# A change to a kernel

A Trainium2 kernel in raw Bass. Each change is traced through the code before it is run; then its result is given, and at the end why.

## The inputs

From the reference program:

~~~python
kernel_name = 'mk_gnn_resnorm_d4_gnn_r16_14e615'
~~~

The reference program's inputs, by name, type and shape:

~~~text
x: float32 [3125, 128]
src: int32 [53125]
dst: int32 [53125]
edge_attr_64: float32 [53125, 64]
edge_type_4: int32 [53125]
edge_weight: float32 [53125]
node_type_3: int32 [3125]
L0_gnn_W_R: float32 [4, 256, 128]
L0_gnn_b_R: float32 [4, 128]
L0_gnn_W_Q: float32 [4, 128, 128]
L0_gnn_b_Q: float32 [4, 128]
L0_gnn_W_K: float32 [4, 128, 128]
L0_gnn_b_K: float32 [4, 128]
L0_gnn_W_V: float32 [4, 128, 128]
L0_gnn_b_V: float32 [4, 128]
L0_gnn_a_w: float32 [256, 1]
L0_gnn_a_b: float32 [1]
L1_gnn_W1: float32 [320, 128]
L1_gnn_b1: float32 [128]
L1_gnn_W2: float32 [128, 128]
L1_gnn_b2: float32 [128]
L1_gnn_Wn: float32 [128, 128]
L1_gnn_bn: float32 [128]
L1_gnn_gamma: float32 [128]
L1_gnn_beta: float32 [128]
L2_gnn_global_context: float32 [64]
L2_gnn_Wk: float32 [3, 128, 128]
L2_gnn_Wq: float32 [3, 128, 128]
L2_gnn_Wv: float32 [3, 128, 128]
L2_gnn_rel_att: float32 [8, 16, 16]
L2_gnn_rel_msg: float32 [8, 16, 16]
L2_gnn_rel_pri: float32 [8]
L2_gnn_Wa: float32 [3, 128, 128]
L2_gnn_skip: float32 [3]
L2_gnn_ln_g: float32 [128]
L2_gnn_ln_b: float32 [128]
L2_gnn_film_w: float32 [64, 256]
L2_gnn_film_b: float32 [256]
~~~

## The kernel

This version passes the check below. Parts that the changes do not touch are left out, as marked.

~~~python
from contextlib import ExitStack
import concourse.bass as bass
from concourse import mybir
from concourse.alu_op_type import AluOpType as ALU
ACT = mybir.ActivationFunctionType
AX = mybir.AxisListType
F32 = mybir.dt.float32
I32 = mybir.dt.int32
P = 128
N = 3125
D = 128
E = 53125
J = 4
GE = J * P
Q = -(-E // GE)
T = Q * J
R = 4
H, DH = 8, 16
NT = 3
REL = 64
CTX = 64
K4 = 4
NGRP = -(-(N + 1 + P) // GE)
NP = NGRP * GE
WIN = 32
# ... lines 26 to 28 left out
BUCKET = 64
NB = -(-(N + 1) // BUCKET)
U = 4
KN = 5
GN = KN * P
NG = -(-N // GN)
CH = 13
NCH = Q // CH
RING = 2 * CH
NODES = NG * GN
REACH = 64
NEAR = 16
NEAR_KEYS = NEAR * R
# ... lines 42 to 44 left out
READY = [E // N * GN * (g + 1) // GE + 1 for g in range(NG - 1)] + [Q - 1]
SAFE = [E // N * GN * (g + 1) // GE - 3 for g in range(NG - 1)] + [Q - 1]
def build(nc, x, src, dst, edge_attr_64, edge_type_4, edge_weight, node_type_3,
# ... lines 48 to 65 left out
    near_row = dram("group_offsets", [Q, GE])
# ... lines 67 to 72 left out
    def sb(name, shape, dt=F32):
        return top.enter_context(nc.sbuf_tensor(name, shape, dt))
    ident = sb("ident", [P, P])
# ... lines 76 to 82 left out
    through = sb("through", [H, Q + 2])
    wide = sb("wide", [1, 6], I32)
    lane = sb("lane", [P, P // WIN])
# ... lines 86 to 94 left out
    def lay_out(src_t, w_t, near_t, part_t):
        with ExitStack() as ctx:
            def tmp(name, shape, dt=F32):
                return ctx.enter_context(nc.sbuf_tensor(name, shape, dt))
            def sem(name):
                return ctx.enter_context(nc.semaphore(name))
# ... lines 101 to 276 left out
                    def turn(n, frm):
                        for j in range(J):
                            mm = pe.transpose(ps[n][:, j, :], frm[:, j * P:(j + 1) * P], ident[0:Q, 0:Q])
                        mm.then_inc(turned, 1)
# ... lines 281 to 306 left out
    def scope(ctx, tag, slots=2):
        taken = []
        def sem(name):
            taken.append(nc.alloc_semaphore(f"{tag}_{name}"))
            return taken[-1]
# ... lines 312 to 315 left out
        return (lambda name, shape, dt=F32: ctx.enter_context(nc.sbuf_tensor(f"{tag}_{name}", shape, dt)),
                lambda name, shape: ctx.enter_context(nc.psum_tensor(f"{tag}_{name}", shape, F32)),
# ... lines 318 to 357 left out
    def hold(eng, semaphore, count):
        if not (isinstance(count, int) and count <= 0):
            eng.wait_ge(semaphore, count)
    def node_rows(table, g):
        return table[g * GN:(g + 1) * GN, :].rearrange("(a k) f -> a (k f)", k=KN)
    def of_nodes(sums, g, k, step=1, r=0):
        first = (g * GN + k) * step + r
        return sums[:, first:first + (P - 1) * KN * step + 1:KN * step]
# ... lines 366 to 444 left out
                    def turn(g):
                        pe.wait_ge(x_in[g % 2], 16 * (g // 2 + 1))
                        hold(pe, xt_ready, g)
                        for k in range(KN):
                            mm = pe.transpose(ps_x[:, k, :], xg[:, g % 2, k, :], ident[:, :])
                        mm.then_inc(turned, 1)
                    def project(g):
                        pe.wait_ge(xt_ready, g + 1)
                        for k in range(KN):
                            at = KN * g + k
                            hold(pe, up_out, at - 1)
                            pe.matmul(ps_up[at % 2][:, :], xt[:, g % 2, k, :], w_up[:, :, :].rearrange("f r g -> f (r g)"), start=True, stop=True).then_inc(up_mm, 1)
                            hold(pe, low_out, at - 1)
                            pe.matmul(ps_low[at % 2][:, :], xt[:, g % 2, k, :], w_low[:, :, :].rearrange("f r g -> f (r g)"), start=True, stop=True).then_inc(low_mm, 1)
# ... lines 459 to 468 left out
                    def copy_x(g):
                        act.wait_ge(turned, g + 1)
                        hold(act, low_mm, KN * (g - 1))
                        act.copy(xt[:, g % 2, :, :], ps_x[:, 0:KN, :]).then_inc(xt_ready, 1)
# ... lines 473 to 521 left out
    def rel_layer(u_cols, agg, share, parts):
        with ExitStack() as ctx:
            tmp, psum, sem, pair = scope(ctx, "e0")
            GS, SLOTS, WS, KS, SS, AHEAD = 6, CH + 8, 3, 2, 2, CH + 8
# ... lines 526 to 569 left out
            turned, xt_ready, tab_mm, rows_out, stored = (sem(n) for n in ("turned", "xt_ready", "tab_mm", "rows_out", "stored"))
            JOIN, PARTS, N_WEIGHTS = 15, 13, 3 + J
            pairs = [(0, 2), (2, 4), (4, KN)]
            flat = lambda a: a.rearrange("r q n -> r (q n)")
            spread_made, expanded, joined, shaped, scaled, reduced = (sem(n) for n in
# ... lines 575 to 577 left out
            node_marked, marked, distant, parted_keys, summed, added, shared, parted, tiles_told = (sem(n) for n in
# ... lines 579 to 642 left out
            def pe_program(pe, nw, early):
# ... lines 644 to 717 left out
                def turn(g):
                    pe.wait_ge(normed, g + 1)
                    for k in range(KN):
                        mm = pe.transpose(tiles_n[:, k, :], x_sb[:, g, k, :], ident[:, :])
                    mm.then_inc(turned, 1)
# ... lines 723 to 755 left out
            def act_program(act, nw, early):
# ... lines 757 to 764 left out
                def mark_nodes(p, w):
# ... lines 766 to 768 left out
                    for j in range(J):
                        far = act.activation(distance[:, j, 0:n], marked_by, ACT.Abs, bias=tile_part_t[:, p * J + j:p * J + j + 1], scale=-1.0)
# ... lines 771 to 811 left out
                def copy_x(g):
                    act.wait_ge(turned, g + 1)
                    act.wait_ge(elu, g + 1)
                    act.copy(xt[:, :, :], tiles_n).then_inc(xt_ready, 1)
                def table_rows(g, n):
                    a, b = pairs[n]
                    if n == 0:
                        hold(act, stored, 32 * g)
                    act.wait_ge(tab_mm, 3 * g + n + 1)
                    act.copy(rows[:, :, a:b, :].rearrange("p h k f -> p k h f"),
                             ps_n[:, n % 2, 0:(b - a) * 2 * D].rearrange("p (k h f) -> p k h f", h=2, f=D)).then_inc(rows_out, 1)
# ... lines 823 to 862 left out
            def dve_program(dve, nw, early):
# ... lines 864 to 875 left out
                def mark(p, w):
                    c, i = divmod(p, CH)
                    at = nw * p + w
                    hold(dve, summed, at - 1)
                    dve.wait_ge(node_marked, at + 1)
                    dve.wait_ge(attn_ready, c + 1)
                    dve.tensor_tensor(typed[:, at % 2, :, :, :], onehot[:, at % 2, :, :].unsqueeze(3).to_broadcast([P, J, TCOLS, R]),
                                      attn[:, c % 2, i, :, :].unsqueeze(2).to_broadcast([P, J, TCOLS, R]), ALU.mult).then_inc(marked, 1)
# ... lines 884 to 1001 left out
                def join_scale(g):
# ... lines 1003 to 1016 left out
                    for n in range(2):
                        a = n * (GN // 2)
                        hot = dve.tensor_scalar(at_node[:, a:a + GN // 2], iota[0:Q, 0:GN // 2], float(g * GN + a), first_s[:, 0:1], ALU.add, ALU.is_equal)
# ... lines 1020 to 1041 left out
                dve.tensor_reduce(of_tile[:, :], ident[0:J * R, 0:J * R].rearrange("p (j r) -> p j r", r=R), AX.X, ALU.add).then_inc(tiles_told, 1)
# ... lines 1043 to 1048 left out
                if nw > 1:
                    dve.memset(onehot[:, :, :, :], 0.0).then_inc(cleared, 1)
                    dve.wait_ge(cleared, 1)
                for t, g, part in turns(early):
# ... lines 1053 to 1065 left out
                    if nw == 1 and 0 <= p + 1 < Q:
                        mark(p + 1, 0)
# ... lines 1068 to 1103 left out
                def _(dve):
                    tiles_and_spread(dve, lambda nw, early: dve_program(dve, nw, early))
# ... lines 1106 to 1130 stand in the diff
            att, msg, pri = tmp("att", [P, H, DH]), tmp("msg", [P, H, DH]), tmp("pri", [P, H])
            zeros = tmp("zeros", [P, D])
            types, mask = tmp("types", [P, NG, KN], I32), tmp("mask", [P, NT, NG * KN])
            r1, y, z, v, y2 = (tmp(n, [P, 2, KN, D]) for n in ("r1", "y", "z", "v", "y2"))
            masked, xt = tmp("masked", [P, 2, KN, NT, D]), tmp("xt", [P, 2, NT, D])
            rows, q_rows = tmp("rows", [P, 2, KN, 2 * D]), tmp("q_rows", [P, 2, KN, D])
            stats, mean_var = tmp("stats", [P, 2, KN, 6]), tmp("mean_var", [P, 2, KN, 2])
# ... lines 1138 to 1144 stand in the diff
            stat2, aggr2, eps2, rooted2, flipped2, normed2, masked_made = (sem(n) for n in
                ("stat2", "aggr2", "eps2", "rooted2", "flipped2", "normed2", "masked_made"))
            x_turned, xt_ready, tab_mm, kv_out, q_out, pads_st = (sem(n) for n in ("x_turned", "xt_ready", "tab_mm", "kv_out", "q_out", "pads_st"))
            stored = pair("stored")
            below_made, shifted_down, by_edge_in = sem("below_made"), sem("shifted_down"), sem("by_edge_in")
            N_WEIGHTS = 9 + 2 * H
            wide_b = lambda a: a[:, :].unsqueeze(1).to_broadcast([P, KN, D])
# ... lines 1152 to 1161 stand in the diff
                    hold(pool, h_mm, q - GS + 1)
                    pool.nop(nofuse=True)
                    for j in range(J):
                        pool.indirect_dma_start(gathered[:, q % GS, j, :], None, msg_table,
                                                bass.IndirectOffsetOnAxis(ap=src_idx[:, q * J + j:q * J + j + 1], axis=0)).then_inc(src_in[q % GS], 16)
            def sync_program(sp, nw, early):
# ... lines 1168 to 1182 stand in the diff
                        sp.dma_start(lhs[0:REACH, at % WS, :], msg_window[bass.ds(base + w * REACH, REACH), :]).then_inc(win_in[at % WS], 16)
                def store(g):
# ... lines 1185 to 1191 left out
                sp.wait_ge(cleared, 4)
                for s in range(WS):
                    sp.dma_start(lhs[REACH:REACH + REL, s, :], L1_gnn_W1[2 * D:, :]).then_inc(weights_in, 16)
                sp.dma_start(w2[:, :], L1_gnn_W2).then_inc(weights_in, 16)
                sp.dma_start(b1[:, :], L1_gnn_b1.rearrange("(f a) -> f a", a=1)).then_inc(weights_in, 16)
# ... lines 1197 to 1203 stand in the diff
                    if t < Q:
                        load(t)
                    if t == 2:
                        sp.dma_start(wn[:, :], L1_gnn_Wn).then_inc(node_weights_in, 16)
                        for to, frm in ((bn, L1_gnn_bn), (gamma, L1_gnn_gamma), (beta, L1_gnn_beta)):
# ... lines 1209 to 1219 left out
                    store(late[t])
                sp.wait_ge(pads_st, 16 * 4)
# ... lines 1222 to 1267 stand in the diff
                    for n, w in enumerate((wk, wv)):
                        hold(pe, w_out, n)
                        for t in range(NT):
                            mm = pe.transpose(ps_x[:, t, :], w[:, t, :], ident[:, :])
                        mm.then_inc(w_mm, 1)
                    pe.wait_ge(w_out, 2)
                    pe.wait_ge(ready, 2)
                    for t in range(NT):
                        hold(pe, w_out, 2 + t)
                        pe.matmul(ps_r[:, 0:D], wkt[:, 0, t, :], att[:, :, :].rearrange("c h o -> c (h o)"), start=True, stop=True)
                        pe.matmul(ps_r[:, D:2 * D], wkt[:, 1, t, :], msg[:, :, :].rearrange("c h o -> c (h o)"), start=True, stop=True).then_inc(w_mm, 1)
# ... lines 1279 to 1286 stand in the diff
                    pe.wait_ge(masked_made, g + 1)
                    pe.wait_ge(w_out, 2 + NT)
                    hold(pe, xt_ready, at)
                    for t in range(NT):
                        mm = pe.transpose(ps_x[:, t, :], masked[:, g % 2, k, t, :], ident[:, :])
                    mm.then_inc(x_turned, 1)
                def project(at):
                    pe.wait_ge(xt_ready, at + 1)
                    hold(pe, q_out, at)
                    for t in range(NT):
                        mm = pe.matmul(ps_r[:, 0:C], xt[:, at % 2, t, :], w_all[:, t, :], start=(t == 0), stop=(t == NT - 1))
                    mm.then_inc(tab_mm, 1)
# ... lines 1299 to 1315 stand in the diff
                    if t == 6:
# ... lines 1317 to 1343 stand in the diff
                        act.copy(wkt[:, n, :, :], ps_x[:, 0:NT, :]).then_inc(w_out, 1)
                    act.wait_ge(node_weights_in, 16 * N_WEIGHTS)
                    for t in range(NT):
                        act.wait_ge(w_mm, 3 + t)
                        act.copy(w_all[:, t, 0:2 * D], ps_r[:, 0:2 * D]).then_inc(w_out, 1)
                def first_root(g):
                    act.wait_ge(eps, g + 1)
                    hold(act, flipped, g - 1)
                    act.activation(root[:, g % 2, :], var_eps[:, g % 2, :], ACT.Sqrt).then_inc(rooted, 1)
                def second_root(g):
                    act.wait_ge(eps2, g + 1)
                    hold(act, flipped2, g - 1)
                    act.activation(root2[:, g % 2, :], var_eps2[:, g % 2, :], ACT.Sqrt).then_inc(rooted2, 1)
                def copy_x(at):
                    act.wait_ge(x_turned, at + 1)
                    hold(act, tab_mm, at - 1)
                    act.copy(xt[:, at % 2, :, :], ps_x[:, 0:NT, :]).then_inc(xt_ready, 1)
                def table_rows(at):
                    g, k = divmod(at, KN)
                    if k == 0:
                        hold(act, stored[g % 2], 32 * (g // 2))
                    act.wait_ge(tab_mm, at + 1)
                    act.copy(rows[:, g % 2, k, :], ps_r[:, 0:2 * D]).then_inc(kv_out, 1)
# ... lines 1367 to 1407 stand in the diff
                        at = nw * q + w
# ... lines 1409 to 1415 stand in the diff
                                      accum_out=below[:, n:n + 1]).then_inc(below_made, 1)
                def weights():
                    dve.wait_ge(node_weights_in, 16 * N_WEIGHTS)
                    dve.tensor_scalar(pri[:, :], pri[:, :], DH ** -0.5, None, ALU.mult).then_inc(ready, 1)
                    for t in range(NT):
                        dve.tensor_scalar(mask[:, t, :], types[:, :, :].rearrange("p g k -> p (g k)"), float(t), None, ALU.is_equal).then_inc(masks, 1)
                    dve.wait_ge(ready, 1)
                    dve.tensor_tensor(att[:, :, :], att[:, :, :], pri[:, :].unsqueeze(2).to_broadcast([P, H, DH]), ALU.mult).then_inc(ready, 1)
# ... lines 1424 to 1432 stand in the diff
                                                 op0=ALU.max, op1=ALU.add).then_inc(summed, 1)
                        dve.wait_ge(summed, g + 1)
                        stats_of(dve, y[:, s, :, :], stats[:, s, :, :], mean_var[:, s, :, :], var_eps[:, s, :], stat, aggr, eps, g + 1)
                def norm(g):
# ... lines 1437 to 1445 left out
                    dve.tensor_tensor(r1[:, s, :, :], z[:, s, :, :], wide_b(gamma), ALU.mult).then_inc(scaled, 1)
                    dve.wait_ge(scaled, 2 * g + 2)
                    dve.tensor_tensor(y2[:, s, :, :], r1[:, s, :, :], v[:, s, :, :], ALU.add).then_inc(again, 1)
                    dve.wait_ge(again, g + 1)
                    stats_of(dve, y2[:, s, :, :], stats2[:, s, :, :], mean_var2[:, s, :, :], var_eps2[:, s, :], stat2, aggr2, eps2, g + 1)
                def norm_again(g):
# ... lines 1452 to 1460 left out
                    for k in range(KN):
                        for t in range(NT):
                            mk = dve.tensor_scalar(masked[:, s, k, t, :], x_sb[:, g, k, :], mask[:, t, g * KN + k:g * KN + k + 1], None, ALU.mult)
                    mk.then_inc(masked_made, 1)
                dve.memset(agg1[:, :], 0.0).then_inc(cleared, 1)
                dve.memset(att[:, :, :], 0.0).then_inc(cleared, 1)
                dve.memset(msg[:, :, :], 0.0).then_inc(cleared, 1)
                dve.memset(zeros[:, :], 0.0).then_inc(cleared, 1)
                dve.tensor_scalar(steps_down[:, :], iota[:, :], -1.0, None, ALU.mult).then_inc(cleared, 1)
                dve.tensor_scalar(bounds[:, :], iota[:, 0:NB], float(BUCKET), None, ALU.mult).then_inc(cleared, 1)
                dve.wait_ge(cleared, 6)
# ... lines 1472 to 1488 stand in the diff
                    if t == 6:
                        weights()
# ... lines 1491 to 1494 left out
                        dve.tensor_copy(bucket[:, :], bucket_i[:, :]).then_inc(shifted_down, 1)
                    if t in range(FIRST_BOUND, FIRST_BOUND + NB):
# ... lines 1497 to 1507 stand in the diff
                def _(pool):
# ... lines 1509 to 1521 left out
    def head_and_rows(agg2, parts, below, bucket, first_bucket, bucket_base):
        with ExitStack() as ctx:
            tmp, psum, sem, pair = scope(ctx, "e2")
            ROWS = CH * H
            RING, WS = 24, 3
            SIZES = [CH] * NCH
            PARTS = len(SIZES)
            AT = [sum(SIZES[:c]) for c in range(PARTS + 1)]
            SOFT_AT = [AT[c + 1] for c in range(PARTS)]
            NODE_STEPS = 17
            chunk_of = [(c, i) for c in range(PARTS) for i in range(SIZES[c])]
            kv = tmp("kv", [P, RING, J, 2 * D])
            offsets, window = tmp("offsets", [P, WS, GE]), tmp("window", [P, WS, D])
            spread = tmp("spread", [P, 2, GE])
# ... lines 1536 to 1543 left out
            onehot, weighted = tmp("onehot", [P, 2, J, REACH + 2]), tmp("weighted", [P, 2, J, D])
# ... lines 1545 to 1551 left out
            wa = tmp("wa", [P, NT, D])
            gain, own, shift = tmp("gain", [P, D]), tmp("own", [P, D]), tmp("shift", [P, D])
            context = tmp("context", [CTX, 1])
            skip, alpha = tmp("skip", [P, NT]), tmp("alpha", [P, NT])
# ... lines 1556 to 1562 left out
            TU, RS, PIECE = 2 * J, 6, 4
            minus_after, renew = tmp("minus_after", [P, P]), tmp("renew", [P, NB, TU])
            inside, tally = tmp("inside", [P, 2, NB, TU]), tmp("tally", [P, 2, NB, TU])
            carry, picked = tmp("carry", [P, 2, NB]), tmp("picked", [P, NB, TU])
# ... lines 1567 to 1582 left out
            ps_a = [psum(f"ps_a{s}", [P, 512]) for s in range(2)]
# ... lines 1584 to 1587 left out
            ps_n = [psum(f"ps_n{s}", [P, 512]) for s in range(2)]
            cleared, set_up = sem("cleared"), sem("set_up")
# ... lines 1590 to 1595 left out
            distant, spread_made, expanded, taken, reduced, weighed, marked, marked_far, summed, parted, added = (sem(n) for n in
# ... lines 1597 to 1602 left out
            weights_in, pre, sig, film_mm, h_mm, kept, blended, stat, aggr, eps, rooted, flipped, shaped = (sem(n) for n in
# ... lines 1604 to 1606 left out
            SOFT, JOIN, N_WEIGHTS, SET_UP = 9, 16, 8, 4
# ... lines 1608 to 1719 left out
            def pe_program(pe, nw, gw, early):
# ... lines 1721 to 1814 left out
                for t, ps, g, part in turns(early):
# ... lines 1816 to 1827 left out
                    turn = count_of(t, early)
# ... lines 1829 to 1844 left out
            def act_program(act, nw, gw, early):
# ... lines 1846 to 1855 left out
                def mark(p):
                    hold(act, summed, nw * (p - 1))
                    for j in range(J):
                        far = act.activation(onehot[:, p % 2, j, :], marks[:, :], ACT.Abs, bias=part_t[:, p * J + j:p * J + j + 1], scale=-1.0)
                    far.then_inc(apart_made, 1)
                    act.wait_ge(apart_made, p + 1)
                    act.activation(onehot[:, p % 2, :, :], onehot[:, p % 2, :, :], ACT.Relu, bias=1.0, scale=-1.0).then_inc(marked, 1)
# ... lines 1863 to 1877 left out
                def first_root(g):
                    act.wait_ge(eps, g + 1)
                    hold(act, flipped, g)
                    act.activation(root[:, :], var_eps[:, :], ACT.Sqrt).then_inc(rooted, 1)
                def second_root(g):
                    act.wait_ge(eps2, g + 1)
                    hold(act, flipped2, g)
                    act.activation(root2[:, :], var_eps2[:, :], ACT.Sqrt).then_inc(rooted2, 1)
# ... lines 1886 to 1913 left out
            def dve_program(dve, nw, gw, early):
# ... lines 1915 to 1921 left out
                def mark(u):
# ... lines 1923 to 1946 left out
                def base_piece(b):
                    n, side = divmod(b, 2)
# ... lines 1949 to 2069 left out
                def join_shares(g):
# ... lines 2071 to 2087 left out
                    for n in range(2):
                        a = n * (GN // 2)
                        hot = dve.tensor_scalar(at_node[:, a:a + GN // 2], iota[0:Q, 0:GN // 2], float(g * GN + a), first_s[:, 0:1], ALU.add, ALU.is_equal)
# ... lines 2091 to 2192 left out
                for t, ps, g, part in turns(early):
# ... lines 2194 to 2200 left out
                    turn = count_of(t, early)
# ... lines 2202 to 2249 left out
                    turn = count_of(t - 1, early)
# ... lines 2251 to 2268 left out
    def last_nodes(first_bucket, bucket_base):
        with ExitStack() as ctx:
            tmp, psum, sem, pair = scope(ctx, "n3")
            RS, HS, SIDE = 3, 4, 2 * BUCKET
            PER = 4
# ... lines 2274 to 2277 left out
            bias, y, z = (tmp(n, [P, 2, KN, D]) for n in ("bias", "y", "z"))
            stats, mean_var = tmp("stats", [P, 2, KN, 6]), tmp("mean_var", [P, 2, KN, 2])
            var_eps, root, inverse = (tmp(n, [P, 2, KN]) for n in ("var_eps", "root", "inverse"))
            ps_a = [psum(f"ps_a{s}", [P, SIDE]) for s in range(2)]
            ps_n = [psum(f"ps_n{s}", [P, 8, D]) for s in range(2)]
            rows_in = pair("rows_in", RS)
            cleared, moved, shifted, marked, distant, marked_a, summed, added, n_mm, own_made, mixed, stat, aggr, eps, rooted, flipped, normed = (sem(n) for n in
# ... lines 2285 to 2322 left out
            def pe_program(pe, nw, early):
# ... lines 2324 to 2335 left out
                def update(g):
                    pe.wait_ge(added, nw * (min(READY[g], Q - 1) + 1))
                    hold(pe, mixed, g - 1)
                    for k in range(KN):
                        mm = pe.matmul(ps_n[g % 2][:, k, :], of_nodes(sums, g, k), ident[:, :], start=True, stop=True)
                    mm.then_inc(n_mm, 1)
# ... lines 2342 to 2346 left out
            def act_program(act, nw, early):
                def mark(q):
# ... lines 2349 to 2352 left out
                    for j in range(J):
                        far = act.activation(distance[:, j, :], iota[:, 0:SIDE], ACT.Abs, bias=apart[:, c % 2, q % PER, j:j + 1], scale=-1.0)
# ... lines 2355 to 2358 left out
                def own(g):
                    hold(act, mixed, g - 1)
                    act.mul(bias[:, g % 2, :, :], x_sb[:, g, :, :], 1.25).then_inc(own_made, 1)
                def first_root(g):
                    act.wait_ge(eps, g + 1)
                    hold(act, flipped, g - 1)
                    act.activation(root[:, g % 2, :], var_eps[:, g % 2, :], ACT.Sqrt).then_inc(rooted, 1)
# ... lines 2366 to 2372 left out
            def dve_program(dve, nw, early):
# ... lines 2374 to 2378 left out
                def mark(q, w):
                    at = nw * q + w
                    c = q // PER
                    dve.wait_ge(shifted, c + 1)
                    hold(dve, summed, at - HS + 1)
                    dve.tensor_tensor(onehot[:, at % HS, :, :], iota[:, 0:SIDE].unsqueeze(1).to_broadcast([P, J, SIDE]),
                                      apart[:, c % 2, q % PER, :].unsqueeze(2).to_broadcast([P, J, SIDE]), ALU.is_equal).then_inc(marked, 1)
                def add(q, w, base):
                    at = nw * q + w
                    to = bass.ds(base + w * SIDE, SIDE)
                    dve.wait_ge(summed, at + 1)
                    hold(dve, added, at)
                    dve.tensor_tensor(sums[:, to], sums[:, to], ps_a[at % 2][:, :], ALU.add).then_inc(added, 1)
# ... lines 2392 to 2394 left out
                def mix(g):
# ... lines 2396 to 2398 left out
                    dve.scalar_tensor_tensor(out=y[:, s, :, :], in0=ps_n[s][:, 0:KN, :], scalar=0.75,
                                             in1=bias[:, s, :, :], op0=ALU.mult, op1=ALU.add).then_inc(mixed, 1)
                    dve.wait_ge(mixed, g + 1)
# ... lines 2402 to 2411 left out
                dve.memset(sums[:, :], 0.0).then_inc(cleared, 1)
                dve.wait_ge(cleared, 1)
# ... lines 2414 to 2417 left out
                for t, g, part in turns(early):
                    if nw > 1 and t < Q:
# ... lines 2420 to 2422 left out
                        for w in range(nw):
                            if w:
                                dve.wait_ge(marked, nw * t + w)
                                dve.tensor_scalar(apart[:, t // PER % 2, t % PER, :], apart[:, t // PER % 2, t % PER, :], float(SIDE), None, ALU.subtract).then_inc(moved, 1)
# ... lines 2427 to 2429 left out
                    if nw == 1 and t + 2 < Q:
                        if (t + 2) % PER == 0:
                            shift((t + 2) // PER)
                        if not by_scalar(t + 2, nw):
                            mark(t + 2, 0)
# ... lines 2435 to 2453 left out
    with ExitStack() as layer0:
# ... lines 2455 to 2458 left out
        with ExitStack() as front:
            by_edge = [front.enter_context(nc.sbuf_tensor(f"first_{n}", [P, T], F32)) for n in ("src_t", "w_t", "minus_near_t", "part_t")]
# ... lines 2461 to 2463 left out
    src_t, w_t, near_t, part_t = (sb(n, [P, T]) for n in ("src_t", "w_t", "minus_near_t", "part_t"))
# ... lines 2465 to 2467 left out
    agg1 = layer1.enter_context(nc.sbuf_tensor("agg1", [P, NODES + GE], F32))
    messages(agg1, below, tile_part_t)
# ... lines 2470 to 2477 left out
def kernel(**inputs):
    import numpy as np
    import concourse.bacc as bacc
    from concourse.bass_utils import run_bass_kernel_spmd
# ... lines 2482 to 2488 stand in the diff
    build(nc, **args)
    result = run_bass_kernel_spmd(nc, [arrays], core_ids=[0])
    return result.results[0]["out_0_dram"]
~~~

## The check

Each version is built for the chip and then run in the instruction-level simulator with its race detector on. The run must end, and the outputs must be finite and agree with the reference within bounds. A version can fail by a data race, a semaphore race, a deadlock, NaN or inf, wrong values, a read of memory that it has not written, or a refusal by the build. The simulator fills memory that was never written with NaN and refuses most reads of bytes that still belong to an earlier tile.

## Change 1, to the kernel above

~~~diff
--- before.py
+++ after.py
@@ -1106,25 +1106,29 @@
     def messages(agg1, below, bucket):
         with ExitStack() as ctx:
             tmp, psum, sem, pair = scope(ctx, "e1")
-            GS, WS, HS = 6, 4, 6
+            GS, WS, HS, KS, AS, MS, PM, SS = 8, 4, 8, 3, 2, 3, 2, 2
             C = 3 * D
             PASSES = GE // REACH
             FIRST_BOUND = 12
+            L_MARK, L_HIDE, L_SEND, L_BIAS, L_RELU, L_COLLECT, L_ADD = 2, 1, 2, 3, 3, 4, 5
+            UPDATE, FIRST_ROOT, NORM, SECOND_ROOT, AGAIN, TURN = (0, 2), 5, 6, 7, 8, 9
+            PARTS = TURN + 2 * (KN - 1) + 5
             w2 = tmp("w2", [P, D])
             b1, b2 = tmp("b1", [P, 1]), tmp("b2", [P, D])
             gathered = tmp("gathered", [P, GS, J, D])
-            mixed = tmp("mixed", [P, HS, J, REACH + REL])
+            picks = tmp("picks", [P, HS, J, REACH])
             bounds, lower, bucket_i = tmp("bounds", [P, NB]), tmp("lower", [P, 2, T]), tmp("bucket_i", [P, T], I32)
             hot, steps_down = tmp("hot", [P, PASSES - 1, J, REACH]), tmp("steps_down", [P, GE])
-            lhs, rhs = tmp("lhs", [P, WS, D]), tmp("rhs", [P, 2, GE])
-            hidden, shifted, message = (tmp(n, [P, 2, J, D]) for n in ("hidden", "shifted", "message"))
-            ps_t, ps_m, ps_a = psum("ps_t", [P, J, P]), psum("ps_m", [P, J, D]), psum("ps_a", [P, REACH])
-            ps_h = [psum(f"ps_h{s}", [P, J, D]) for s in range(2)]
+            lhs, rhs = tmp("lhs", [P, WS, D]), tmp("rhs", [P, HS, GE])
+            offsets, far = tmp("offsets", [REACH, KS, GE]), tmp("far", [REACH, GE])
+            hidden = tmp("hidden", [P, AS, J, D])
+            shifted, message = (tmp(n, [P, MS, J, D]) for n in ("shifted", "message"))
+            ps_h = [psum(f"ps_h{s}", [P, J, D]) for s in range(AS)]
+            ps_m = [psum(f"ps_m{s}", [P, J, D]) for s in range(PM)]
             weights_in, win_in, attr_in, src_in = sem("weights_in"), pair("win_in", WS), pair("attr_in", HS), pair("src_in", GS)
-            cleared, tail_in, marked, turned, copied, sides_mm, h_mm, h_out, m_mm, biased, m_out, a_mm, added = (sem(n) for n in
-                ("cleared", "tail_in", "marked", "turned", "copied", "sides_mm", "h_mm", "h_out", "m_mm", "biased", "m_out", "a_mm", "added"))
-            full = (E - (Q - 1) * GE) // P
-            rest = E - (Q - 1) * GE - full * P
+            near_in = pair("near_in", KS)
+            cleared, marked, spread_made, sides_mm, h_mm, h_out, m_mm, biased, m_out, a_mm, added = (sem(n) for n in
+                ("cleared", "marked", "spread_made", "sides_mm", "h_mm", "h_out", "m_mm", "biased", "m_out", "a_mm", "added"))
             wn, bn, gamma, beta = tmp("wn", [P, D]), tmp("bn", [P, D]), tmp("gamma", [P, D]), tmp("beta", [P, D])
             wk, wv, wkt = tmp("wk", [P, NT, D]), tmp("wv", [P, NT, D]), tmp("wkt", [P, 2, NT, D])
             w_all = tmp("w_all", [P, NT, C])
@@ -1138,7 +1142,8 @@
             var_eps, root, inverse = (tmp(n, [P, 2, KN]) for n in ("var_eps", "root", "inverse"))
             stats2, mean_var2 = tmp("stats2", [P, 2, KN, 6]), tmp("mean_var2", [P, 2, KN, 2])
             var_eps2, root2, inverse2 = (tmp(n, [P, 2, KN]) for n in ("var_eps2", "root2", "inverse2"))
-            ps_n, ps_x, ps_r = psum("ps_n", [P, K4, D]), psum("ps_x", [P, K4, D]), psum("ps_r", [P, 512])
+            ps_x, ps_r = psum("ps_x", [P, K4, D]), psum("ps_r", [P, 512])
+            ps_a = [psum(f"ps_a{s}", [P, REACH]) for s in range(SS)]
             node_weights_in, ready, w_mm, w_out, masks, n_mm, n_out, summed, stat, aggr, eps, rooted, flipped, normed, scaled, again = (sem(n) for n in
                 ("node_weights_in", "ready", "w_mm", "w_out", "masks", "n_mm", "n_out", "summed", "stat", "aggr", "eps", "rooted", "flipped", "normed",
                  "scaled", "again"))
@@ -1152,10 +1157,10 @@
             def turns(early):
                 steps, at = {}, -1
                 for g in range(NG):
-                    at = max(READY[g] + 5 if early and g < NG - 1 else Q + 4, at + 1)
-                    for part in range(KN + 8):
+                    at = max(READY[g] + L_ADD + 1 if early and g < NG - 1 else Q + L_ADD, at + 1)
+                    for part in range(PARTS):
                         steps[at + part] = (g, part)
-                    at += KN + 7
+                    at += PARTS - 1
                 return [(t, *steps.get(t, (None, None))) for t in range(at + 1)]
             def pool_program(pool):
                 for q in range(Q):
@@ -1168,15 +1173,10 @@
                 def load(q):
                     base = group_base_of(sp.engine, q)
                     hold(sp, sides_mm, nw * (q - HS + 1))
-                    hold(sp, a_mm, nw * (q - HS + 1))
-                    s = q % HS
-                    if q < Q - 1:
-                        sp.dma_start(mixed[:, s, :, REACH:REACH + REL], edge_attr_64[q * GE:(q + 1) * GE, :].rearrange("(j p) f -> p j f", p=P)).then_inc(attr_in[s], 16)
-                    else:
-                        sp.dma_start(mixed[0:rest, s, full, REACH:REACH + REL], edge_attr_64[E - rest:E, :]).then_inc(tail_in, 16)
-                        sp.wait_ge(tail_in, 16)
-                        sp.dma_start(mixed[:, s, 0:full, REACH:REACH + REL],
-                                     edge_attr_64[q * GE:q * GE + full * P, :].rearrange("(j p) f -> p j f", p=P)).then_inc(attr_in[s], 16)
+                    hold(sp, spread_made, nw * (q - KS + 1))
+                    sp.dma_start(offsets[:, q % KS, :], near_row[q:q + 1, :].broadcast_to([REACH, GE])).then_inc(near_in[q % KS], 16)
+                    n = min(GE, E - q * GE)
+                    sp.dma_start(rhs[REACH:REACH + REL, q % HS, 0:n], edge_attr_64[:, q * GE:q * GE + n]).then_inc(attr_in[q % HS], 16)
                     for w in range(nw):
                         at = nw * q + w
                         hold(sp, sides_mm, at - WS + 1)
@@ -1197,7 +1197,7 @@
                 sp.dma_start(b2[:, :], across(L1_gnn_b2, D)).then_inc(weights_in, 16)
                 late = {}
                 for t, g, part in turns(early):
-                    if part == KN + 7:
+                    if part == PARTS - 1:
                         late[t + 5] = g
                     if t in late:
                         store(late.pop(t))
@@ -1222,46 +1222,35 @@
                 sp.wait_ge(stored[0], 32 * (-(-NG // 2)))
                 sp.wait_ge(stored[1], 32 * (NG // 2))
             def pe_program(pe, nw, early):
-                def sides(q):
-                    s, s2 = q % HS, q % 2
-                    pe.wait_ge(attr_in[s], 16 * (q // HS + 1))
-                    pe.wait_ge(marked, q + 1)
-                    hold(pe, h_out, q - 1)
-                    for w in range(nw):
-                        at = nw * q + w
-                        hold(pe, copied, at)
-                        for j in range(J):
-                            if w == 0:
-                                mm = pe.transpose(ps_t[:, j, :], mixed[:, s, j, :], ident[:, :])
-                            else:
-                                mm = pe.transpose(ps_t[0:REACH, j, :], hot[:, w - 1, j, :], ident[:, :])
-                        mm.then_inc(turned, 1)
-                        if nw > 1:
-                            first_layer(q, w)
                 def first_layer(q, w):
                     at = nw * q + w
-                    k = P if w == 0 else REACH
+                    k, side = (P, rhs[:, q % HS, :]) if w == 0 else (REACH, far[:, :])
+                    if w == 0:
+                        pe.wait_ge(attr_in[q % HS], 16 * (q // HS + 1))
+                        hold(pe, h_out, q - AS + 1)
                     pe.wait_ge(win_in[at % WS], 16 * (at // WS + 1))
-                    pe.wait_ge(copied, at + 1)
-                    pe.matmul(ps_h[q % 2][:, :, :], lhs[0:k, at % WS, :], rhs[0:k, at % 2, :], start=(w == 0), stop=False, skip_group_check=True).then_inc(sides_mm, 1)
+                    pe.wait_ge(spread_made, at + 1)
+                    pe.matmul(ps_h[q % AS][:, :, :], lhs[0:k, at % WS, :], side, start=(w == 0), stop=False, skip_group_check=True).then_inc(sides_mm, 1)
                 def own(q):
                     pe.wait_ge(src_in[q % GS], 16 * J * (q // GS + 1))
                     for j in range(J):
-                        mm = pe.matmul(ps_h[q % 2][:, j, :], gathered[:, q % GS, j, :], ident[:, :], start=False, stop=True, skip_group_check=True)
+                        mm = pe.matmul(ps_h[q % AS][:, j, :], gathered[:, q % GS, j, :], ident[:, :], start=False, stop=True, skip_group_check=True)
                     mm.then_inc(h_mm, 1)
                 def send(q):
                     pe.wait_ge(h_out, q + 1)
-                    hold(pe, biased, q)
+                    hold(pe, biased, q - PM + 1)
                     for j in range(J):
-                        mm = pe.matmul(ps_m[:, j, :], hidden[:, q % 2, j, :], w2[:, :], start=True, stop=True)
+                        mm = pe.matmul(ps_m[q % PM][:, j, :], hidden[:, q % AS, j, :], w2[:, :], start=True, stop=True)
                     mm.then_inc(m_mm, 1)
                 def collect(q):
                     pe.wait_ge(m_out, q + 1)
+                    pe.wait_ge(marked, q + 1)
                     for w in range(nw):
-                        hold(pe, added, nw * q + w)
+                        at = nw * q + w
+                        hold(pe, added, at - SS + 1)
                         for j in range(J):
-                            picked = mixed[:, q % HS, j, 0:REACH] if w == 0 else hot[:, w - 1, j, :]
-                            mm = pe.matmul(ps_a[:, :], message[:, q % 2, j, :], picked, start=(j == 0), stop=(j == J - 1))
+                            picked = picks[:, q % HS, j, :] if w == 0 else hot[:, w - 1, j, :]
+                            mm = pe.matmul(ps_a[at % SS][:, :], message[:, q % MS, j, :], picked, start=(j == 0), stop=(j == J - 1))
                         mm.then_inc(a_mm, 1)
                 def weights():
                     pe.wait_ge(node_weights_in, 16 * N_WEIGHTS)
@@ -1279,8 +1268,11 @@
                 def update(g, half):
                     pe.wait_ge(added, nw * (min(READY[g], Q - 1) + 1))
                     hold(pe, n_out, 2 * g + half)
-                    for k in range(K4 * half, KN if half else K4):
-                        mm = pe.matmul(ps_n[:, k % K4, :], of_nodes(agg1, g, k), wn[:, :], start=True, stop=True)
+                    hold(pe, xt_ready, KN * g)
+                    if g == 0:
+                        pe.wait_ge(w_out, 2)
+                    for k in range(NT * half, KN if half else NT):
+                        mm = pe.matmul(ps_x[:, k % NT, :], of_nodes(agg1, g, k), wn[:, :], start=True, stop=True)
                     mm.then_inc(n_mm, 1)
                 def turn(at):
                     g, k = divmod(at, KN)
@@ -1299,17 +1291,16 @@
                 pe.wait_ge(weights_in, 16 * (WS + 3))
                 for t, g, part in turns(early):
                     if nw == 1:
-                        if 0 <= t - 1 < Q:
-                            first_layer(t - 1, 0)
-                            own(t - 1)
                         if t < Q:
-                            sides(t)
-                        if 0 <= t - 2 < Q:
-                            send(t - 2)
-                        if 0 <= t - 3 < Q:
-                            collect(t - 3)
+                            first_layer(t, 0)
+                            own(t)
+                        if 0 <= t - L_SEND < Q:
+                            send(t - L_SEND)
+                        if 0 <= t - L_COLLECT < Q:
+                            collect(t - L_COLLECT)
                     elif t < Q:
-                        sides(t)
+                        for w in range(nw):
+                            first_layer(t, w)
                         own(t)
                         send(t)
                         collect(t)
@@ -1317,27 +1308,22 @@
                         weights()
                     if g is None:
                         continue
-                    if part < 2:
-                        update(g, part)
-                    if 6 <= part < KN + 6:
-                        turn(KN * g + part - 6)
-                    if 7 <= part < KN + 7:
-                        project(KN * g + part - 7)
+                    if part in UPDATE:
+                        update(g, UPDATE.index(part))
+                    k, odd = divmod(part - TURN, 2)
+                    if odd == 0 and 1 <= k <= KN:
+                        project(KN * g + k - 1)
+                    if odd == 0 and 0 <= k < KN:
+                        turn(KN * g + k)
             def act_program(act, nw, early):
-                def copy(q, w):
-                    at = nw * q + w
-                    k = P if w == 0 else REACH
-                    act.wait_ge(turned, at + 1)
-                    hold(act, sides_mm, at - 1)
-                    act.copy(rhs[0:k, at % 2, :], ps_t[0:k, :, :].rearrange("k j e -> k (j e)")).then_inc(copied, 1)
                 def hide(q):
                     act.wait_ge(h_mm, q + 1)
-                    hold(act, m_mm, q - 1)
-                    act.activation(hidden[:, q % 2, :, :], ps_h[q % 2][:, :, :], ACT.Relu, bias=b1[:, 0:1]).then_inc(h_out, 1)
+                    hold(act, m_mm, q - AS + 1)
+                    act.activation(hidden[:, q % AS, :, :], ps_h[q % AS][:, :, :], ACT.Relu, bias=b1[:, 0:1]).then_inc(h_out, 1)
                 def send(q):
                     act.wait_ge(biased, q + 1)
-                    hold(act, a_mm, nw * (q - 1))
-                    act.activation(message[:, q % 2, :, :], shifted[:, q % 2, :, :], ACT.Relu).then_inc(m_out, 1)
+                    hold(act, a_mm, nw * (q - MS + 1))
+                    act.activation(message[:, q % MS, :, :], shifted[:, q % MS, :, :], ACT.Relu).then_inc(m_out, 1)
                 def weights():
                     for n in range(2):
                         act.wait_ge(w_mm, n + 1)
@@ -1367,41 +1353,44 @@
                     act.copy(q_rows[:, g % 2, k, :], ps_r[:, 2 * D:C]).then_inc(q_out, 1)
                 act.wait_ge(weights_in, 16 * (WS + 3))
                 for t, g, part in turns(early):
-                    if g is not None:
-                        if part == 2:
-                            first_root(g)
-                        if part == 4:
-                            second_root(g)
-                        if 8 <= part:
-                            table_rows(KN * g + part - 8)
-                        if 7 <= part < KN + 7:
-                            copy_x(KN * g + part - 7)
                     if nw == 1:
-                        if 0 <= t - 1 < Q:
-                            hide(t - 1)
-                        if t < Q:
-                            copy(t, 0)
-                        if 0 <= t - 2 < Q:
-                            send(t - 2)
+                        if 0 <= t - L_HIDE < Q:
+                            hide(t - L_HIDE)
+                        if 0 <= t - L_RELU < Q:
+                            send(t - L_RELU)
                     elif t < Q:
-                        for w in range(nw):
-                            copy(t, w)
                         hide(t)
                         send(t)
                     if t == 6:
                         weights()
+                    if g is None:
+                        continue
+                    if part == FIRST_ROOT:
+                        first_root(g)
+                    if part == SECOND_ROOT:
+                        second_root(g)
+                    k, odd = divmod(part - TURN, 2)
+                    if odd == 0 and 2 <= k < KN + 2:
+                        table_rows(KN * g + k - 2)
+                    if odd == 0 and 1 <= k <= KN:
+                        copy_x(KN * g + k - 1)
             def dve_program(dve, nw, early):
+                def spread(q, w):
+                    at = nw * q + w
+                    side = rhs[0:REACH, q % HS, :] if w == 0 else far[:, :]
+                    dve.wait_ge(near_in[q % KS], 16 * (q // KS + 1))
+                    hold(dve, sides_mm, at if w else nw * (q - HS + 1))
+                    dve.tensor_scalar(side, offsets[:, q % KS, :], -float(w * REACH), lane[0:REACH, 0:1], ALU.add, ALU.is_equal).then_inc(spread_made, 1)
                 def mark(q):
                     hold(dve, a_mm, nw * (q - (HS if nw == 1 else 1) + 1))
-                    hold(dve, turned, nw * (q - HS + 1))
                     near = near_t[:, q * J:(q + 1) * J].unsqueeze(2).to_broadcast([P, J, REACH])
                     for w in range(1, nw):
                         dve.tensor_tensor(hot[:, w - 1, :, :], steps_down[:, w * REACH:(w + 1) * REACH].unsqueeze(1).to_broadcast([P, J, REACH]), near, ALU.is_equal)
-                    dve.tensor_tensor(mixed[:, q % HS, :, 0:REACH], steps_down[:, 0:REACH].unsqueeze(1).to_broadcast([P, J, REACH]), near, ALU.is_equal).then_inc(marked, 1)
+                    dve.tensor_tensor(picks[:, q % HS, :, :], steps_down[:, 0:REACH].unsqueeze(1).to_broadcast([P, J, REACH]), near, ALU.is_equal).then_inc(marked, 1)
                 def bias(q):
                     dve.wait_ge(m_mm, q + 1)
-                    hold(dve, m_out, q - 1)
-                    dve.tensor_tensor(shifted[:, q % 2, :, :], ps_m[:, :, :], b2[:, :].unsqueeze(1).to_broadcast([P, J, D]), ALU.add).then_inc(biased, 1)
+                    hold(dve, m_out, q - MS + 1)
+                    dve.tensor_tensor(shifted[:, q % MS, :, :], ps_m[q % PM][:, :, :], b2[:, :].unsqueeze(1).to_broadcast([P, J, D]), ALU.add).then_inc(biased, 1)
                 def add(q):
                     base = group_base_of(dve.engine, q)
                     for w in range(nw):
@@ -1409,7 +1398,7 @@
                         to = bass.ds(base + w * REACH, REACH)
                         dve.wait_ge(a_mm, at + 1)
                         hold(dve, added, at)
-                        dve.tensor_tensor(agg1[:, to], agg1[:, to], ps_a[:, :], ALU.add).then_inc(added, 1)
+                        dve.tensor_tensor(agg1[:, to], agg1[:, to], ps_a[at % SS][:, :], ALU.add).then_inc(added, 1)
                 def count(n):
                     hold(dve, below_made, n - 1)
                     dve.tensor_scalar(lower[:, n % 2, :], src_t[:, :], float(BUCKET * n), 0.0, ALU.is_lt, ALU.add,
@@ -1424,9 +1413,9 @@
                     dve.wait_ge(masks, NT)
                 def update(g, half):
                     s = g % 2
-                    a, b = (K4, KN) if half else (0, K4)
+                    a, b = (NT, KN) if half else (0, NT)
                     dve.wait_ge(n_mm, 2 * g + half + 1)
-                    dve.tensor_tensor(r1[:, s, a:b, :], ps_n[:, 0:b - a, :], bn[:, :].unsqueeze(1).to_broadcast([P, b - a, D]), ALU.add).then_inc(n_out, 1)
+                    dve.tensor_tensor(r1[:, s, a:b, :], ps_x[:, 0:b - a, :], bn[:, :].unsqueeze(1).to_broadcast([P, b - a, D]), ALU.add).then_inc(n_out, 1)
                     if half:
                         dve.wait_ge(n_out, 2 * g + 2)
                         dve.scalar_tensor_tensor(out=y[:, s, :, :], in0=r1[:, s, :, :], scalar=0.0, in1=x_sb[:, g, :, :],
@@ -1472,17 +1461,22 @@
                 dve.wait_ge(weights_in, 16 * (WS + 3))
                 dve.wait_ge(by_edge_in, 16 * 4)
                 if nw == 1:
-                    mark(0)
-                    mark(1)
+                    for q in range(L_MARK):
+                        spread(q, 0)
+                        mark(q)
                 for t, g, part in turns(early):
                     if nw == 1:
-                        if t + 2 < Q:
-                            mark(t + 2)
-                        if 0 <= t - 4 < Q:
-                            add(t - 4)
-                        if 0 <= t - 2 < Q:
-                            bias(t - 2)
+                        if t + L_MARK < Q:
+                            spread(t + L_MARK, 0)
+                        if 0 <= t - L_BIAS < Q:
+                            bias(t - L_BIAS)
+                        if t + L_MARK < Q:
+                            mark(t + L_MARK)
+                        if 0 <= t - L_ADD < Q:
+                            add(t - L_ADD)
                     elif t < Q:
+                        for w in range(nw):
+                            spread(t, w)
                         mark(t)
                         bias(t)
                         add(t)
@@ -1497,11 +1491,11 @@
                         count(t - FIRST_BOUND)
                     if g is None:
                         continue
-                    if part < 2:
-                        update(g, part)
-                    if part == 3:
+                    if part - 2 in UPDATE:
+                        update(g, UPDATE.index(part - 2))
+                    if part == NORM:
                         norm(g)
-                    if part == 5:
+                    if part == AGAIN:
                         norm_again(g)
             with nc.Block() as block:
                 @block.gpsimd
@@ -2482,7 +2476,7 @@
     nc = bacc.Bacc("TRN2", target_bir_lowering=False, num_devices=1)
     arrays, args = {}, {}
     for name, value in inputs.items():
-        a = np.ascontiguousarray(value)
+        a = np.ascontiguousarray(np.asarray(value).T if name == "edge_attr_64" else value)
         arrays[f"in_{name}_dram"] = a
         args[name] = nc.dram_tensor(f"in_{name}_dram", a.shape, mybir.dt.from_np(a.dtype), kind="ExternalInput").ap()
     args["out"] = nc.dram_tensor("out_0_dram", OUT[0], mybir.dt.from_np(np.dtype(OUT[1])), kind="ExternalOutput").ap()
~~~

### Trace

1. The hunks, in order.
   - Set-up: GS and HS go from 6 to 8. KS, AS, MS, PM, SS and the L_ and part constants are new. `mixed` becomes `picks`, `rhs` gets 8 slots, `offsets` and `far` are new, and `shifted`/`message` get 3 slots. `ps_m` and `ps_a` are doubled; `ps_t`, `ps_n`, `turned`, `copied` and `tail_in` go; `near_in` and `spread_made` come.
   - `turns`: groups have `PARTS` parts.
   - `load`: offsets and transposed attributes go by DMA.
   - `late`: now keyed on `PARTS - 1`.
   - PE: `sides` is removed; `first_layer`, `send`, `collect` and `update` (on `ps_x`) change, as does the schedule.
   - ACT: `copy` is removed and the order changed.
   - DVE: `spread` is added; `mark`, `bias`, `add` and `update` are reindexed.
   - Host: `edge_attr_64` is transposed.

2. Constants. E=53125 and GE=512 give Q=104 and T=416; KN=5 gives GN=640, and N=3125 gives NG=5. PARTS = 9+8+5 = 22. The last group has 53125-52736 = 389 edges. The host array is (64, 53125), so `edge_attr_64[:, q*GE:q*GE+n]` is [64, n], which matches `rhs[REACH:REACH+REL, s, 0:n]`.

3. Is `rhs` fully written in the last group? Slot 103%8=7 gets columns 0:389 only. Slot 7 was filled whole by q=7, 15, ..., 95, so columns 389:512 of partitions 64..127 hold finite attributes of group 95. They reach the messages of padded edges only, and the old tail was stale in the same place. `collect` multiplies those by `picks`, made from the unchanged `near_t` compare. No NaN enters.

4. Operands of the first layer. `spread` writes `rhs[0:REACH, q%HS, :]` with `(offsets - 64w) == lane[0:REACH, 0:1]`, a [64 node, 512 edge] one-hot. `lhs[0:REACH]` holds window rows and `lhs[REACH:]` the attribute weights, so K=128 lines up. Column j*128+p is edge q*512+j*128+p, the order `own` uses. An immediate and a [P,1] pointer in one `tensor_scalar` is a legal mix; all SBUF inputs start at partition 0. The fills of `lane` and `near_row` are left out, so the sign and pads of `group_offsets` and column 0 being the partition number cannot be read here. Nothing printed contradicts them.

5. Slot reuse, nw=1.
   - Attributes: `hold(sp, sides_mm, q-7)` proves the matmul of q-8 complete before slot q%8 is refilled.
   - `rhs[0:64]`: `spread` holds the same count.
   - `offsets`: `spread_made >= q-2` proves spread q-3 done.
   - `picks`: `a_mm >= q-7`, so collect q-8 is done.
   - `ps_h`: `h_out >= q-1`, so hide q-2 is done. `hidden`: `m_mm >= q-1`, send q-2.
   - `ps_m`: `biased >= q-1`, bias q-2. `shifted`: `m_out >= q-2`, relu q-3. `message`: `a_mm >= q-2`, collect q-3.
   - `ps_a`: `added >= at-1`, add at-2.
   - `gathered`: `h_mm >= q-7`, own q-8.
   Each count matches its slot number.

6. DMA semaphores. Could two DMAs fill one count? `near_in` has one semaphore per slot, and the next DMA on it is issued after the spread that waited for the previous full 16. `attr_in` and `win_in` are guarded by `sides_mm` likewise. This is the Trainium skill's rule in DMA: Bandwidth & Descriptors of one semaphore per in-flight slot. No race.

7. Does the pipeline lock? At t=10, PE does first_layer(10) (spread(10), DVE t=8; hide(8), ACT t=9), send(8) (hide(8); bias 0..6, DVE t=9) and collect(6) (relu(6), ACT t=9; adds 0..4, DVE t=9). ACT t=10 does hide(9) (own(9), PE t=9) and relu(7) (bias(7), DVE t=10). DVE t=10 does spread(12) (matmuls 0..4), bias(7) (send(7), PE t=9), mark(12) (collects 0..4), add(5) (collect(5), PE t=9). So PE at t needs others at t-1, ACT at t needs DVE at t, and DVE at t needs PE at t-1. No cycle. SP load(12) needs spreads 0..9 and matmuls 0..8, both earlier. At t=0, DVE first runs spread and mark for 0 and 1, and their holds are non-positive except `near_in`. At the end, add(103) runs at t=108.

8. `weights` at t=6. PE waits there for ACT and DVE at t=6. ACT t=6 needs own(5) and bias(3); DVE t=6 needs send(3), collect(1) and spread(8)'s offsets. All come from PE t<=5 and SP loads that need at most spread_made 6. It closes.

9. Node parts. READY = 22, 43, 64, 86, 103. Early starts are 28, 50, 72, 94 and 116, each 22 parts with no overlap. PE update(g,0) is part 0, DVE's part 2; PE's second half at part 2 waits `n_out >= 2g+1`, given by DVE at part 2, which needs only PE part 0. DVE's second half is part 4, roots 5 and 7, norm 6, `norm_again` 8, first turn 9. Turns fall on 9..17, project and `copy_x` on 11..19, `table_rows` on 13..21. Part 21 is the last part, so nothing is cut off. `project(1)` at 13 holds `q_out >= 1`, which ACT gives at 13 from `tab_mm` of part 11.

10. Does sharing `ps_x` collide? Users are the weight transposes, update and turns. Update(0) waits `w_out >= 2`, after ACT copied both. Update(g) waits `xt_ready >= 5g`, so every copy of earlier groups is finished. The second half waits for DVE's read. Turn waits `masked_made >= g+1`, which DVE issues after its waits on `n_out >= 2g+2`. The halves use columns k%3: 0,1,2 then 0,1, and DVE reads `ps_x[:, 0:b-a, :]` with (0,3) and (3,5). Each matmul is its own start/stop group, so clearing the bank's bits harms no sum.

11. PSUM banks: ps_h 2, ps_m 2, ps_x 1, ps_r 1, ps_a 2, total 8. Before it was also 8 counting `ps_a` as one. Could two 256-byte `ps_a` share a bank and collide between PE writes and DVE reads? In the old order `ps_a` stood before two full-bank `ps_h`, whose 512-column matmuls must not straddle, so placement respects banks there. Whether a small tensor takes a whole bank rests on how `nc.psum_tensor` places it.

12. SBUF growth: picks -4096, gathered +4096, rhs +12288, offsets and far +8192, shifted and message +4096, sum +24576 bytes. The scope's printed tiles add to about 158000 bytes; x_sb 12800, agg1 14848, edge tables 6656 and smaller persistent tiles bring about 199000 against about 208 KiB. Left-out persistent tiles prevent a full total.

13. `agg1` reads. Update still waits `added >= READY+1`, as before, and later adds lie past the range under `early`. The other path lets two final adds be outstanding instead of one; which branch runs is not printed. `store` for group 0 comes at t=54 in SP, which needs engines only at t=49, and loads up to 53 are already issued. For nw>1, `far` is guarded by `hold(dve, sides_mm, at)`.

14. Weighing. No certain fault was found. The riskiest new access is the `ps_x` bank shared by update and turns, closed by `hold(pe, xt_ready, KN * g)` and the wait on `masked_made`. Residual doubts are the unseen fill of `near_row`/`lane`, the SBUF total and small-bank placement. The forecast is a pass.

Verdict before the run: it passes the check (chance of passing: 82 in 100).

### Result

The version passed the check. It also gave the right result on a Trainium2 chip.

## Why change 1 passed

A near version failed with a data race:

~~~text
PsumBankConflict: PSUM bank conflict (core 0): DVE READ(e1_ps_x) and the earlier PE WRITE(e1_ps_x) both use PSUM bank 6, partitions 0-31, and nothing orders them: the earlier instruction is PE instruction #1429 and engine DVE is only synchronized with PE instructions through #1425.
Prior Instruction I-139024 :  PE Matmult out=[dt.float32@e1_ps_x_set+448:[[512, 128], [1, 64]]] in=[dt.float32@e1_picks_set+448:[[2048, 128], [1, 64]], dt.float32@e1_message_set+896:[[1024, 128], [1, 128]]] start_tensor_calc=False stop_tensor_calc=True tile_size=(128, 128) tile_position=(0, 0)  update:S[e1_a_mm]++1
[cut]
~~~

From that version to this one (the hunks that bear on the fault; 8 others are left out):

~~~diff
--- before.py
+++ after.py
@@ -1107,9 +1107,11 @@
         with ExitStack() as ctx:
             tmp, psum, sem, pair = scope(ctx, "e1")
-            GS, WS, HS, KS, AS, MS = 8, 4, 8, 3, 3, 2
+            GS, WS, HS, KS, AS, MS, PM, SS = 8, 4, 8, 3, 2, 3, 2, 2
             C = 3 * D
             PASSES = GE // REACH
             FIRST_BOUND = 12
-            L_MARK, L_HIDE, L_SEND, L_BIAS, L_RELU, L_COLLECT, L_ADD = 2, 1, 2, 2, 2, 3, 4
+            L_MARK, L_HIDE, L_SEND, L_BIAS, L_RELU, L_COLLECT, L_ADD = 2, 1, 2, 3, 3, 4, 5
+            UPDATE, FIRST_ROOT, NORM, SECOND_ROOT, AGAIN, TURN = (0, 2), 5, 6, 7, 8, 9
+            PARTS = TURN + 2 * (KN - 1) + 5
             w2 = tmp("w2", [P, D])
             b1, b2 = tmp("b1", [P, 1]), tmp("b2", [P, D])
@@ -1123,5 +1125,5 @@
             shifted, message = (tmp(n, [P, MS, J, D]) for n in ("shifted", "message"))
             ps_h = [psum(f"ps_h{s}", [P, J, D]) for s in range(AS)]
-            ps_m = [psum(f"ps_m{s}", [P, J, D]) for s in range(MS)]
+            ps_m = [psum(f"ps_m{s}", [P, J, D]) for s in range(PM)]
             weights_in, win_in, attr_in, src_in = sem("weights_in"), pair("win_in", WS), pair("attr_in", HS), pair("src_in", GS)
             near_in = pair("near_in", KS)
@@ -1141,6 +1143,6 @@
             stats2, mean_var2 = tmp("stats2", [P, 2, KN, 6]), tmp("mean_var2", [P, 2, KN, 2])
             var_eps2, root2, inverse2 = (tmp(n, [P, 2, KN]) for n in ("var_eps2", "root2", "inverse2"))
-            ps_n, ps_x, ps_r = psum("ps_n", [P, K4, D]), psum("ps_x", [P, K4, D]), psum("ps_r", [P, 512])
-            ps_a = [ps_x[:, NT, n * REACH:(n + 1) * REACH] for n in range(2)] + [ps_r[:, C + n * REACH:C + (n + 1) * REACH] for n in range(2)]
+            ps_x, ps_r = psum("ps_x", [P, K4, D]), psum("ps_r", [P, 512])
+            ps_a = [psum(f"ps_a{s}", [P, REACH]) for s in range(SS)]
             node_weights_in, ready, w_mm, w_out, masks, n_mm, n_out, summed, stat, aggr, eps, rooted, flipped, normed, scaled, again = (sem(n) for n in
                 ("node_weights_in", "ready", "w_mm", "w_out", "masks", "n_mm", "n_out", "summed", "stat", "aggr", "eps", "rooted", "flipped", "normed",
@@ -1246,8 +1248,8 @@
                     for w in range(nw):
                         at = nw * q + w
-                        hold(pe, added, at - 3)
+                        hold(pe, added, at - SS + 1)
                         for j in range(J):
                             picked = picks[:, q % HS, j, :] if w == 0 else hot[:, w - 1, j, :]
-                            mm = pe.matmul(ps_a[at % 4], message[:, q % MS, j, :], picked, start=(j == 0), stop=(j == J - 1))
+                            mm = pe.matmul(ps_a[at % SS][:, :], message[:, q % MS, j, :], picked, start=(j == 0), stop=(j == J - 1))
                         mm.then_inc(a_mm, 1)
                 def weights():
@@ -1267,6 +1269,9 @@
                     pe.wait_ge(added, nw * (min(READY[g], Q - 1) + 1))
                     hold(pe, n_out, 2 * g + half)
-                    for k in range(K4 * half, KN if half else K4):
-                        mm = pe.matmul(ps_n[:, k % K4, :], of_nodes(agg1, g, k), wn[:, :], start=True, stop=True)
+                    hold(pe, xt_ready, KN * g)
+                    if g == 0:
+                        pe.wait_ge(w_out, 2)
+                    for k in range(NT * half, KN if half else NT):
+                        mm = pe.matmul(ps_x[:, k % NT, :], of_nodes(agg1, g, k), wn[:, :], start=True, stop=True)
                     mm.then_inc(n_mm, 1)
                 def turn(at):
@@ -1391,5 +1399,5 @@
                         dve.wait_ge(a_mm, at + 1)
                         hold(dve, added, at)
-                        dve.tensor_tensor(agg1[:, to], agg1[:, to], ps_a[at % 4], ALU.add).then_inc(added, 1)
+                        dve.tensor_tensor(agg1[:, to], agg1[:, to], ps_a[at % SS][:, :], ALU.add).then_inc(added, 1)
                 def count(n):
                     hold(dve, below_made, n - 1)
@@ -1406,7 +1414,7 @@
                 def update(g, half):
                     s = g % 2
-                    a, b = (K4, KN) if half else (0, K4)
+                    a, b = (NT, KN) if half else (0, NT)
                     dve.wait_ge(n_mm, 2 * g + half + 1)
-                    dve.tensor_tensor(r1[:, s, a:b, :], ps_n[:, 0:b - a, :], bn[:, :].unsqueeze(1).to_broadcast([P, b - a, D]), ALU.add).then_inc(n_out, 1)
+                    dve.tensor_tensor(r1[:, s, a:b, :], ps_x[:, 0:b - a, :], bn[:, :].unsqueeze(1).to_broadcast([P, b - a, D]), ALU.add).then_inc(n_out, 1)
                     if half:
                         dve.wait_ge(n_out, 2 * g + 2)
~~~

The riskiest place is the double-buffered `ps_a`. PE may write one slot while DVE reads the other, since `hold(pe, added, at - SS + 1)` waits only for add at-2. What keeps this safe is `ps_a = [psum(f"ps_a{s}", [P, REACH]) for s in range(SS)]`, if each slot has its own bank. The bank budget allows it: ps_h 2, ps_m 2, ps_x 1, ps_r 1, ps_a 2, total 8.

The near version cut four slots from `ps_x` and `ps_r`, two per bank, with `hold(pe, added, at - 3)`. The message's write at +448 is `ps_x[:, NT, 64:128]`, slot 1; picks +448 and message +896 are both slot 1, j=3. So it is the last matmul of a collect with at%4=1. The DVE read is cut off; it is likely the add of slot 0 one group earlier. Bias had synchronized DVE up to the preceding send, which fits #1425, and the four matmuls of collect end at #1429. Disjoint columns do not help.

The deciding rule is in the message and the Trainium skill's PSUM page: two engines must be ordered per bank and quadrant, not per address. Freeing two banks took AS from 3 to 2 and moved update from `ps_n` into `ps_x`, ordered by `hold(pe, xt_ready, KN * g)`, `n_out` and `masked_made`.

The trace in hindsight. Steps 5, 10 and 11 decided it. Step 5's slot counts recount correctly, and step 11 put the exact question, whether two 256-byte `ps_a` share a bank, but left its answer to how `nc.psum_tensor` places them. The simulator pass settles that doubt for the check, and the separately reported right result on the chip agrees. The pass also settles step 12's space total and step 4's left-out fills of `near_row` and `lane`.

Step 8 is false in "All come from PE t<=5": bias(3), named there, is a DVE instruction issued at t=6; it waits for send(3) of PE t=5, so there is still no cycle. Step 13's non-early path was not traced to its end.

To carry over. When PSUM slots are packed into or split out of shared tensors, check by bank and quadrant, beyond slot reuse: if the hold lets PE write one slot while DVE reads another, the two slots need separate banks or separate quadrants.
